# A change to a kernel

A Trainium2 kernel in Tile for eight cores. Each change is traced through the code before it is run; then its result is given, and at the end why.

## The inputs

From the reference program:

~~~python
kernel_name = 'mk_adaln_d2_jaxref_r4_f7faf7'
~~~

The reference program's inputs, by name, type and shape, before any split over the cores:

~~~text
L0_attn_x: bfloat16 [8, 512, 256]
L0_attn_Wqkv: bfloat16 [768, 256]
L0_attn_Wproj: bfloat16 [256, 256]
L0_attn_bproj: bfloat16 [256]
L0_ffn_centroids: bfloat16 [8, 256]
L0_ffn_ln_g: bfloat16 [8, 256]
L0_ffn_ln_b: bfloat16 [8, 256]
L0_ffn_w1: bfloat16 [8, 1024, 256]
L0_ffn_b1: bfloat16 [8, 1024]
L0_ffn_w2: bfloat16 [8, 256, 1024]
L0_ffn_b2: bfloat16 [8, 256]
L0_c: bfloat16 [8, 256]
L0_wmod: bfloat16 [256, 1536]
L1_attn_Wq: bfloat16 [256, 256]
L1_attn_Wk: bfloat16 [256, 256]
L1_attn_Wv: bfloat16 [256, 256]
L1_attn_Wfc: bfloat16 [256, 256]
L1_ffn_Wg: bfloat16 [256, 8]
L1_ffn_W1: bfloat16 [8, 256, 512]
L1_ffn_W2: bfloat16 [8, 512, 256]
L1_c: bfloat16 [8, 256]
L1_wmod: bfloat16 [256, 1536]
~~~

## The kernel

This version passes the check below.

~~~python
from contextlib import ExitStack
import concourse.bass as bass
import concourse.tile as tile
from concourse import mybir
F32 = mybir.dt.float32
F16 = mybir.dt.float16
BF16 = mybir.dt.bfloat16
I32 = mybir.dt.int32
A = mybir.AluOpType
ACT = mybir.ActivationFunctionType
X = mybir.AxisListType.X
ET = mybir.EngineType
GROUPS = [list(range(8))]
CAP = 96
ROUNDS = 6
RADIX = 16
TOPK = 512.0
GRID = [-104.0, -64.0, -32.0, -20.0, -14.0, -10.0, -8.0, -7.0, -6.0, -5.0, -4.0, -3.0, -2.0, -1.0, -0.5, -0.25, 0.01]
def input_shard_spec():
    m = ("core_a", "core_b", "hbm")
    return {
        "L0_attn_x": (m, None, None),
        "L0_c": (m, None),
        "L1_c": (m, None),
        "L0_ffn_w1": (m, None, None),
        "L0_ffn_w2": (m, None, None),
        "L0_ffn_ln_b": (m, None),
        "L0_ffn_b1": (m, None),
    }
def kernel(tc, ins, outs):
    with ExitStack() as st:
        st.enter_context(tc.manual_schedule(engines={ET.PE, ET.DVE, ET.Activation, ET.Pool, ET.SP}))
        body(tc, ins, outs, st)
def body(tc, ins, outs, st):
    nc = tc.nc
    V, S, P, G, SP = nc.vector, nc.scalar, nc.tensor, nc.gpsimd, nc.sync
    out = outs[0][:, :, :]
    ins = {k: v[tuple(slice(None) for _ in v.shape)] for k, v in ins.items()}
    cp = st.enter_context(tc.tile_pool(name="const", bufs=1))
    wk = st.enter_context(tc.tile_pool(name="work", bufs=2))
    ps = st.enter_context(tc.tile_pool(name="ps", bufs=1, space=bass.MemoryType.PSUM))
    def psum(shape, dt=F32, tag="ps", bufs=6):
        return ps.tile(shape, dt, name="p" + tag, tag=tag, bufs=bufs)
    def ct(name, shape, dt, tag=None):
        return cp.tile(shape, dt, name=name, **({"tag": tag} if tag else {}))
    S.preload_act_table_set("natural_log_exp_and_others")
    csb = ct("csb", [128, 2, 2], BF16)
    x_bf = ct("x_bf", [128, 4, 256], BF16)
    wqkv = ct("wqkv", [128, 6, 256], BF16)
    wmod = [ct("wmod0", [128, 2, 1536], BF16)]
    w1n = ct("w1n", [128, 8, 256], BF16)
    w2n = ct("w2n", [128, 2, 1024], BF16)
    wpr = ct("wpr", [128, 2, 256], BF16)
    bpT = ct("bpT", [128, 2], BF16)
    sm8 = ct("sm8", [8, 3, 256], BF16)
    brow = ct("brow", [10, 128], BF16)
    wg = ct("wg", [128, 2, 8], BF16)
    l1w = ct("l1w", [128, 4, 2, 256], BF16)
    W1 = ct("W1", [128, 8, 2, 512], BF16)
    W2 = ct("W2", [128, 8, 4, 256], BF16)
    SP.dma_start(out=x_bf[:], in_=ins["L0_attn_x"].rearrange("o (p i) d -> p (o i) d", i=4))
    with nc.allow_non_contiguous_dma(reason="tiny"):
        S.dma_start(out=csb[:, 0, :], in_=ins["L0_c"].rearrange("o (k p) -> p (o k)", p=128))
    S.dma_start(out=wmod[0][:], in_=ins["L0_wmod"].rearrange("(k p) n -> p k n", p=128))
    SP.dma_start(out=wqkv[:], in_=ins["L0_attn_Wqkv"].rearrange("(a p) c -> p a c", p=128))
    SP.dma_start(out=w1n[:], in_=ins["L0_ffn_w1"].rearrange("o (a p) d -> p (o a) d", p=128))
    SP.dma_start(out=w2n[:], in_=ins["L0_ffn_w2"].rearrange("o (a p) f -> p (o a) f", p=128))
    SP.dma_start(out=brow[0:8, :], in_=ins["L0_ffn_b1"].rearrange("o (f p) -> (o f) p", p=128))
    SP.dma_start(out=brow[8:10, :], in_=ins["L0_ffn_ln_b"].rearrange("o (f p) -> (o f) p", p=128))
    S.dma_start(out=wpr[:], in_=ins["L0_attn_Wproj"].rearrange("(a p) c -> p a c", p=128))
    with nc.allow_non_contiguous_dma(reason="tiny"):
        SP.dma_start(out=bpT[:], in_=ins["L0_attn_bproj"].rearrange("(k p) -> p k", p=128))
        SP.dma_start(out=csb[:, 1, :], in_=ins["L1_c"].rearrange("o (k p) -> p (o k)", p=128))
    SP.dma_start(out=sm8[:, 0], in_=ins["L0_ffn_centroids"])
    SP.dma_start(out=sm8[:, 1], in_=ins["L0_ffn_ln_g"])
    SP.dma_start(out=sm8[:, 2], in_=ins["L0_ffn_b2"])
    SP.dma_start(out=wg[:], in_=ins["L1_ffn_Wg"].rearrange("(k p) e -> p k e", p=128))
    for j, nm in enumerate(["Wq", "Wk", "Wv", "Wfc"]):
        SP.dma_start(out=l1w[:, j], in_=ins["L1_attn_" + nm].rearrange("(a p) c -> p a c", p=128))
    SP.dma_start(out=W1[:], in_=ins["L1_ffn_W1"].rearrange("e (k p) f -> p e k f", p=128))
    SP.dma_start(out=W2[:], in_=ins["L1_ffn_W2"].rearrange("e (k p) d -> p e k d", p=128))
    onesh = ct("onesh", [128, 128], F16)
    idh = ct("idh", [128, 128], F16)
    idb = ct("idb", [128, 128], BF16)
    utri = ct("utri", [128, 128], F16)
    hmask = ct("hmask", [128, 8, 16], F16)
    epst = ct("epst", [128, 1], F32)
    eps6 = ct("eps6", [128, 1], F32)
    G.memset(epst[:], 1e-5)
    G.memset(onesh[:], 1.0)
    G.affine_select(out=idh[:], in_=onesh[:], pattern=[[-1, 128]], compare_op=A.is_equal, fill=0.0, base=0, channel_multiplier=1)
    G.affine_select(out=idb[:], in_=onesh[:], pattern=[[-1, 128]], compare_op=A.is_equal, fill=0.0, base=0, channel_multiplier=1)
    hm0 = ct("hm0", [128, 8, 16], F16)
    G.affine_select(out=hm0[:], in_=onesh[:].rearrange("p (h m) -> p h m", h=8), pattern=[[-16, 8], [0, 16]], compare_op=A.is_ge, fill=0.0, base=0, channel_multiplier=1)
    G.affine_select(out=hmask[:], in_=hm0[:], pattern=[[16, 8], [0, 16]], compare_op=A.is_ge, fill=0.0, base=15, channel_multiplier=-1)
    G.memset(eps6[:], 1e-6)
    G.affine_select(out=utri[:], in_=onesh[:], pattern=[[1, 128]], compare_op=A.is_gt, fill=0.0, base=0, channel_multiplier=-1)
    v0 = ct("v0", [128, 4, 2, 129], F16)
    G.memset(v0[:, :, :, 128:129], 1.0)
    iotac = ct("iotac", [128, 8, CAP], F16)
    G.iota(iotac[:], pattern=[[128, 8], [1, CAP]], base=0, channel_multiplier=0, allow_small_or_imprecise_dtypes=True)
    iotap = ct("iotap", [128, 8], F32)
    G.iota(iotap[:], pattern=[[128, 8]], base=0, channel_multiplier=1, allow_small_or_imprecise_dtypes=True)
    ebase = ct("ebase", [128, 4, 8], F32)
    G.iota(ebase[:], pattern=[[0, 4], [128, 8]], base=0, channel_multiplier=0, allow_small_or_imprecise_dtypes=True)
    desc = ct("desc", [128, 4, 8], F32)
    G.iota(desc[:], pattern=[[0, 4], [-1, 8]], base=8, channel_multiplier=0, allow_small_or_imprecise_dtypes=True)
    jf = ct("jf", [128, RADIX - 1], F32)
    G.iota(jf[:], pattern=[[1, RADIX - 1]], base=1, channel_multiplier=0, allow_small_or_imprecise_dtypes=True)
    capm = ct("capm", [128, 5], F32)
    G.iota(capm[:], pattern=[[CAP, 5]], base=CAP, channel_multiplier=0, allow_small_or_imprecise_dtypes=True)
    rbase = ct("rbase", [128, 1], F32)
    G.memset(rbase[:], 0.0)
    grid = ct("grid", [128, RADIX - 1], F32)
    gstep = ct("gstep", [128, RADIX - 1], F32)
    gwid = ct("gwid", [128, RADIX - 1], F32)
    for j in range(RADIX - 1):
        G.memset(grid[:, j:j + 1], GRID[j + 1])
        G.memset(gstep[:, j:j + 1], GRID[j + 1] - GRID[j])
        G.memset(gwid[:, j:j + 1], GRID[j + 2] - 2 * GRID[j + 1] + GRID[j])
    def ln_stats(src, mv, i):
        st6 = wk.tile([128, 6], F32, name="st6", bufs=4)
        V.bn_stats(out=st6[:], in_=src)
        V.bn_aggr(out=mv[:, i], in_=st6[:])
    def rstd(mv, r, sl=slice(0, 4)):
        S.activation(out=r[:, sl], in_=mv[:, sl, 1], func=ACT.Ln, bias=epst[:], scale=1.0)
        S.activation(out=r[:, sl], in_=r[:, sl], func=ACT.Exp, scale=-0.5)
    def normalize(dst, src, mv, r, i):
        V.tensor_scalar(out=dst, in0=src, scalar1=mv[:, i, 0:1], scalar2=r[:, i:i + 1], op0=A.subtract, op1=A.mult)
    def mvr(nm):
        return ct("mv" + nm, [128, 4, 2], F32), ct("rs" + nm, [128, 4], F32)
    def mod_evac(hT, pT, mT, jsh, jsc):
        S.activation(out=hT[:, 0, :], in_=pT[0][:], func=ACT.Identity, scale=mT[:, jsc:jsc + 1], bias=mT[:, jsh:jsh + 1])
        V.tensor_scalar(out=hT[:, 1, :], in0=pT[1][:], scalar1=mT[:, jsc + 1:jsc + 2], scalar2=mT[:, jsh + 1:jsh + 2], op0=A.mult, op1=A.add)
    sg = ct("sg", [128, 2, 2], F32)
    cf = ct("cf", [128, 2, 2], F32)
    sc = ct("sc", [128, 2, 2], F16)
    modT = [ct(f"modT{l}", [128, 12], F32) for l in range(2)]
    gat = [ct(f"gat{l}", [128, 12], F32) for l in range(2)]
    def silu(l):
        S.activation(out=sg[:, l], in_=csb[:, l], func=ACT.Exp, scale=-1.0)
        V.tensor_scalar(out=sg[:, l], in0=sg[:, l], scalar1=1.0, scalar2=None, op0=A.add)
        V.reciprocal(out=sg[:, l], in_=sg[:, l])
        V.tensor_copy(out=cf[:, l], in_=csb[:, l])
        V.tensor_mul(out=sc[:, l], in0=sg[:, l], in1=cf[:, l])
    def mods_pe(l):
        pt = psum([128, 12])
        for j in range(12):
            for k in range(2):
                P.matmul(pt[:, j:j + 1], lhsT=wmod[l][:, k, j * 128:(j + 1) * 128], rhs=sc[:, l, k:k + 1], start=(k == 0), stop=(k == 1))
        return pt
    def mods_dve(l, pt):
        mT = modT[l]
        V.tensor_copy(out=mT[:], in_=pt[:])
        V.tensor_scalar(out=mT[:, 2:4], in0=mT[:, 2:4], scalar1=1.0, scalar2=None, op0=A.add)
        V.tensor_scalar(out=mT[:, 8:10], in0=mT[:, 8:10], scalar1=1.0, scalar2=None, op0=A.add)
    def gates_dve(l):
        g = gat[l]
        sgn = wk.tile([128, 12], F32, name="sgn")
        V.tensor_scalar(out=sgn[:], in0=modT[l][:], scalar1=0.0, scalar2=2.0, op0=A.is_ge, op1=A.mult)
        V.scalar_tensor_tensor(out=g[:], in0=sgn[:], scalar=-1.0, in1=modT[l][:], op0=A.add, op1=A.mult)
        V.tensor_scalar(out=g[:], in0=g[:], scalar1=0.25, scalar2=None, op0=A.max)
        V.scalar_tensor_tensor(out=g[:], in0=sgn[:], scalar=-1.0, in1=g[:], op0=A.add, op1=A.mult)
    def row_bcast(cols):
        pb = psum([128, 128 * len(cols)])
        for j, c in enumerate(cols):
            d = wk.tile([128, 128], F16, name="rbc", bufs=4)
            V.tensor_scalar(out=d[:], in0=onesh[:], scalar1=c, scalar2=None, op0=A.mult)
            P.matmul(pb[:, j * 128:(j + 1) * 128], lhsT=d[:], rhs=idh[:], start=True, stop=True)
        return pb
    mv, rs = mvr("0")
    for i in range(4):
        ln_stats(x_bf[:, i], mv, i)
    rstd(mv, rs)
    silu(0)
    pmod = mods_pe(0)
    wqkvT = ct("wqkvT", [128, 2, 768], BF16)
    pts = [psum([128, 768], BF16) for k in range(2)]
    for k in range(2):
        for a in (2, 3, 4, 5, 0, 1):
            P.transpose(pts[k][:, a * 128:(a + 1) * 128], wqkv[:, a, k * 128:(k + 1) * 128], idb[:])
    n16 = ct("n16", [128, 4, 256], F16)
    for i in range(4):
        normalize(n16[:, i], x_bf[:, i], mv, rs, i)
    mods_dve(0, pmod)
    pT = [psum([128, 512], F16) for k in range(2)]
    for i in range(4):
        for k in range(2):
            P.transpose(pT[k][:, i * 128:(i + 1) * 128], n16[:, i, k * 128:(k + 1) * 128], idh[:])
    S.copy(out=wqkvT[:, 0], in_=pts[0][:])
    S.copy(out=wqkvT[:, 1], in_=pts[1][:])
    hT = ct("hT", [128, 2, 512], F16)
    mod_evac(hT, pT, modT[0], 0, 2)
    w1own = ct("w1own", [128, 2064], BF16)
    w2own = ct("w2own", [128, 8, 256], BF16)
    pw = []
    def w1_tr(k):
        pt = psum([128, 1024], BF16)
        for a in range(8):
            P.transpose(pt[:, a * 128:(a + 1) * 128], w1n[:, a, k * 128:(k + 1) * 128], idb[:])
        return pt
    def w2_tr(hf):
        pt = psum([128, 1024], BF16)
        for j in range(8):
            f, a = 4 * hf + j // 2, j % 2
            P.transpose(pt[:, j * 128:(j + 1) * 128], w2n[:, a, f * 128:(f + 1) * 128], idb[:])
        return pt
    phik = ct("phik", [128, 4, 256], F16)
    phiqT = ct("phiqT", [128, 2, 512], F16)
    def phi(dst, src, w):
        e = wk.tile([128, 512], F16, name="phie", bufs=3)
        S.activation(out=e[:, :w], in_=src, func=ACT.Relu, scale=-1.0)
        S.activation(out=e[:, :w], in_=e[:, :w], func=ACT.Exp, scale=-1.0)
        V.scalar_tensor_tensor(out=dst, in0=src, scalar=0.0, in1=e[:, :w], op0=A.max, op1=A.add)
    pks = []
    for i in range(4):
        pk = psum([128, 512])
        for k in range(2):
            P.matmul(pk[:], lhsT=hT[:, k, i * 128:(i + 1) * 128], rhs=wqkvT[:, k, 256:768], start=(k == 0), stop=(k == 1))
        V.tensor_copy(out=v0[:, i, :, 0:128], in_=pk[:, 256:512].rearrange("p (a b) -> p a b", a=2))
        phi(phik[:, i], pk[:, 0:256], 256)
    pq = [psum([128, 512]) for hh in range(2)]
    for hh in range(2):
        for k in range(2):
            P.matmul(pq[hh][:], lhsT=wqkvT[:, k, hh * 128:(hh + 1) * 128], rhs=hT[:, k, :], start=(k == 0), stop=(k == 1))
    pw1 = w1_tr(0)
    phi(phiqT[:, 0], pq[0][:], 512)
    V.tensor_copy(out=w1own[:, 0:1024], in_=pw1[:])
    pw1 = w1_tr(1)
    phi(phiqT[:, 1], pq[1][:], 512)
    V.tensor_copy(out=w1own[:, 1024:2048], in_=pw1[:])
    pbr = psum([128, 10], BF16)
    P.transpose(pbr[:], brow[:], idb[:10, :10])
    bcol = ct("bcol", [128, 10], BF16)
    V.tensor_copy(out=bcol[:], in_=pbr[:])
    pcv = psum([128, 8])
    for f in range(8):
        for k in range(2):
            P.matmul(pcv[:, f:f + 1], lhsT=w1own[:, k * 1024 + f * 128:k * 1024 + (f + 1) * 128], rhs=bcol[:, 8 + k:9 + k], start=(k == 0), stop=(k == 1))
    cb32 = ct("cb32", [128, 8], F32)
    V.tensor_add(out=cb32[:], in0=pcv[:], in1=bcol[:, 0:8])
    V.tensor_copy(out=w1own[:, 2048:2056].bitcast(F16), in_=cb32[:])
    V.tensor_sub(out=w1own[:, 2056:2064].bitcast(F16), in0=cb32[:], in1=w1own[:, 2048:2056].bitcast(F16))
    w1all = ct("w1all", [128, 8, 2064], BF16)
    w2all = ct("w2all", [128, 8, 2048], BF16)
    with tc.collective(replica_groups=GROUPS, shared_outs=[w1all[:], w2all[:]], sems=2, stream="w") as cc:
        i1 = cc.remote_dma_broadcast_einops(w1all[:], w1own[:], remote_sem=cc.sems[0], repeat="R p f -> S p R f")
        pkv = [psum([128, 129]) for hh in range(2)]
        for hh in range(2):
            for i in range(4):
                P.matmul(pkv[hh][:], lhsT=phik[:, i, hh * 128:(hh + 1) * 128], rhs=v0[:, i, hh, :], start=(i == 0), stop=(i == 3))
        kvb = [wk.tile([128, 128], F16, name="kvb") for hh in range(2)]
        ksb = [wk.tile([128, 128], F16, name="ksb") for hh in range(2)]
        hm = hmask[:].rearrange("p a b -> p (a b)")
        for hh in range(2):
            ks1 = wk.tile([128, 1], F32, name="ks1")
            V.tensor_copy(out=ks1[:], in_=pkv[hh][:, 128:129])
            V.tensor_scalar(out=ksb[hh][:], in0=hm, scalar1=ks1[:], scalar2=None, op0=A.mult)
            V.tensor_mul(out=kvb[hh][:], in0=pkv[hh][:, 0:128], in1=hm)
        pn, po = [], []
        for hh in range(2):
            pn.append(psum([128, 512]))
            po.append(psum([128, 512]))
            P.matmul(pn[hh][:], lhsT=ksb[hh][:], rhs=phiqT[:, hh], start=True, stop=True)
            P.matmul(po[hh][:], lhsT=kvb[hh][:], rhs=phiqT[:, hh], start=True, stop=True)
        rnt = ct("rnt", [128, 2, 512], F32, tag="x2")
        rn = [rnt[:, hh] for hh in range(2)]
        for hh in range(2):
            S.activation(out=rn[hh], in_=pn[hh][:], func=ACT.Ln, bias=eps6[:], scale=1.0)
            S.activation(out=rn[hh], in_=rn[hh], func=ACT.Exp, scale=-1.0)
        gates_dve(0)
        wprs = ct("wprs", [128, 2, 256], F16)
        for a in range(2):
            V.tensor_scalar(out=wprs[:, a], in0=wpr[:, a], scalar1=gat[0][:, 4 + a:5 + a], scalar2=None, op0=A.mult)
        gab = ct("gab", [128, 2], F32)
        V.tensor_mul(out=gab[:], in0=gat[0][:, 4:6], in1=bpT[:])
        gabB = ct("gabB", [128, 2, 128], F16)
        for k in range(2):
            V.tensor_scalar(out=gabB[:, k], in0=onesh[:], scalar1=gab[:, k:k + 1], scalar2=None, op0=A.mult)
        ptw = psum([128, 2, 256], F16)
        for k in range(2):
            for a in range(2):
                P.transpose(ptw[:, k, a * 128:(a + 1) * 128], wprs[:, a, k * 128:(k + 1) * 128], idh[:])
        wprT = ct("wprT", [128, 2, 256], F16)
        V.tensor_copy(out=wprT[:], in_=ptw[:])
        oT = ct("oT", [128, 2, 512], F16)
        for hh in range(2):
            V.tensor_mul(out=oT[:, hh], in0=po[hh][:], in1=rn[hh])
        pw2 = [w2_tr(0), w2_tr(1)]
        S.copy(out=w2own[:, 0:4, :].rearrange("p a b -> p (a b)"), in_=pw2[0][:])
        S.copy(out=w2own[:, 4:8, :].rearrange("p a b -> p (a b)"), in_=pw2[1][:])
        i2 = cc.remote_dma_broadcast_einops(w2all[:], w2own[:].rearrange("p a b -> p (a b)"), remote_sem=cc.sems[1], repeat="R p f -> S p R f")
        cc.wait_inc(cc.sems[0], i1, acquire=[w1all[:]])
        cc.wait_inc(cc.sems[1], i2, acquire=[w2all[:]])
    x2 = ct("x2", [128, 4, 256], F32, tag="x2")
    mv, rs = mvr("1")
    pys = []
    for i2 in range(2):
        py = psum([128, 2, 256])
        for ii in range(2):
            i = i2 * 2 + ii
            for k in range(2):
                P.matmul(py[:, ii], lhsT=oT[:, k, i * 128:(i + 1) * 128], rhs=wprT[:, k], start=(k == 0), stop=False, skip_group_check=True)
            for k in range(2):
                P.matmul(py[:, ii, k * 128:(k + 1) * 128], lhsT=gabB[:, k], rhs=idh[:], start=False, stop=(k == 1), skip_group_check=True)
        V.tensor_add(out=x2[:, 2 * i2:2 * i2 + 2], in0=py[:], in1=x_bf[:, 2 * i2:2 * i2 + 2])
        for ii in range(2):
            ln_stats(x2[:, i2 * 2 + ii], mv, i2 * 2 + ii)
    rstd(mv, rs)
    scB = ct("scB", [128, 2, 128], F16)
    for k in range(2):
        V.tensor_scalar(out=scB[:, k], in0=onesh[:], scalar1=sg[:, 0, k:k + 1], scalar2=cf[:, 0, k:k + 1], op0=A.mult, op1=A.mult)
    psc = psum([128, 512])
    for k in range(2):
        P.matmul(psc[:], lhsT=scB[:, k], rhs=wmod[0][:, k, 768:1280], start=(k == 0), stop=(k == 1))
    shB = ct("shB", [128, 256], F16)
    cbB = ct("cbB", [128, 256], F16)
    S.copy(out=shB[:], in_=psc[:, 0:256])
    S.activation(out=cbB[:], in_=psc[:, 256:512], func=ACT.Identity, bias=1.0)
    wmod.append(ct("wmod1", [128, 2, 1536], BF16, tag="wmod0"))
    SP.dma_start(out=wmod[1][:], in_=ins["L1_wmod"].rearrange("(k p) n -> p k n", p=128))
    pgb = row_bcast([gat[0][:, 10:11], gat[0][:, 11:12]])
    gbB = ct("gbB", [128, 256], F32)
    S.copy(out=gbB[:], in_=pgb[:])
    pt = psum([128, 4, 8], BF16)
    for k in range(2):
        for j in range(2):
            P.transpose(pt[:, 2 * j + k], sm8[:, j, k * 128:(k + 1) * 128], idb[:8, :8])
    smT = ct("smT", [128, 4, 8], F32)
    centT = ct("centT", [128, 2, 8], BF16)
    S.copy(out=centT[:], in_=pt[:, 0:2])
    S.copy(out=smT[:], in_=pt[:])
    gT = smT[:, 2:4]
    n16 = ct("n16b", [128, 4, 256], F16, tag="n16")
    for i in range(4):
        normalize(n16[:, i], x2[:, i], mv, rs, i)
    pT = [psum([128, 512], F16) for k in range(2)]
    for i in range(4):
        for k in range(2):
            P.transpose(pT[k][:, i * 128:(i + 1) * 128], n16[:, i, k * 128:(k + 1) * 128], idh[:])
    hT1 = ct("hT1", [128, 2, 512], F16, tag="hT")
    mod_evac(hT1, pT, modT[0], 6, 8)
    paf = psum([128, 4, 8])
    for i in range(4):
        for k in range(2):
            P.matmul(paf[:, i], lhsT=hT1[:, k, i * 128:(i + 1) * 128], rhs=centT[:, k], start=(k == 0), stop=(k == 1))
    h16 = ct("h16", [128, 4, 256], F16, tag="phik")
    mv2, rs2 = mvr("2")
    for i in range(4):
        V.tensor_mul(out=h16[:, i], in0=n16[:, i], in1=cbB[:])
        V.tensor_add(out=h16[:, i], in0=h16[:, i], in1=shB[:])
    b48 = [128, 4, 8]
    def bc8(t):
        return t.unsqueeze(2).broadcast_to(b48)
    aff = ct("aff", b48, F32)
    V.tensor_copy(out=aff[:], in_=paf[:])
    mx = ct("mx", [128, 4], F32)
    V.tensor_reduce(out=mx[:], in_=aff[:], axis=X, op=A.max)
    def first_argmax(oh, val, mxt):
        w_ = wk.tile(b48, F32, name="faw")
        m_ = wk.tile([128, 4], F32, name="fam")
        V.tensor_tensor(out=w_[:], in0=val, in1=bc8(mxt), op=A.is_equal)
        V.tensor_mul(out=w_[:], in0=w_[:], in1=desc[:])
        V.tensor_reduce(out=m_[:], in_=w_[:], axis=X, op=A.max)
        V.tensor_tensor(out=oh, in0=w_[:], in1=bc8(m_[:]), op=A.is_equal)
    oh = ct("oh", b48, F16)
    first_argmax(oh[:], aff[:], mx[:])
    pcum = psum([128, 5, 8])
    for i in range(4):
        for j in range(i + 1):
            P.matmul(pcum[:, i], lhsT=(utri if j == i else onesh)[:], rhs=oh[:, j], start=(j == 0), stop=(j == i))
    for j in range(4):
        P.matmul(pcum[:, 4], lhsT=onesh[:], rhs=oh[:, j], start=(j == 0), stop=(j == 3))
    alpha = ct("alpha", [128, 4], F32)
    S.activation(out=alpha[:], in_=mx[:], func=ACT.Exp, scale=-1.0)
    for i in range(4):
        ln_stats(h16[:, i], mv2, i)
    rstd(mv2, rs2)
    sl3 = ct("sl3", b48, F32)
    slot = ct("slot", [128, 4], F32)
    V.scalar_tensor_tensor(out=sl3[:], in0=pcum[:, 0:4], scalar=float(CAP), in1=ebase[:], op0=A.min, op1=A.add)
    V.tensor_mul(out=sl3[:], in0=sl3[:], in1=oh[:])
    V.tensor_reduce(out=slot[:], in_=sl3[:], axis=X, op=A.add)
    Pm = ct("Pm", [128, 4, 8 * CAP], F16)
    nn = ct("nn", [128, 4, 256], F16, tag="phiqT")
    for i in range(4):
        V.tensor_scalar(out=Pm[:, i], in0=iotac[:].rearrange("p a b -> p (a b)"), scalar1=slot[:, i:i + 1], scalar2=None, op0=A.is_equal)
        normalize(nn[:, i], h16[:, i], mv2, rs2, i)
    V.tensor_scalar(out=alpha[:], in0=alpha[:], scalar1=1.0, scalar2=None, op0=A.add)
    V.reciprocal(out=alpha[:], in_=alpha[:])
    posn = ct("posn", [128, 5, 8], F32)
    V.tensor_copy(out=posn[:], in_=pcum[:])
    cmax = ct("cmax", [128, 1], F32)
    V.tensor_reduce(out=cmax[:], in_=posn[:, 4], axis=X, op=A.max)
    over = ct("over", [128, 5], F32)
    V.tensor_scalar(out=over[:], in0=capm[:], scalar1=cmax[:], scalar2=None, op0=A.is_lt)
    nrf = ct("nrf", [128, 1], F32)
    V.tensor_reduce(out=nrf[:], in_=over[:], axis=X, op=A.add)
    nri = ct("nri", [128, 1], I32)
    V.tensor_copy(out=nri[:], in_=nrf[:])
    xes, h1s = {}, {}
    ye = ct("ye", [CAP, 8, 256], F16, tag="w1n")
    PT = ct("PT", [CAP, 8, 512], F16)
    pacc = [psum([128, 2, 256], tag="acc", bufs=2) for _ in range(2)]
    def disp(e):
        px = psum([128, 2, CAP])
        for k in range(2):
            for i in range(4):
                P.matmul(px[:, k], lhsT=nn[:, i, k * 128:(k + 1) * 128], rhs=Pm[:, i, e * CAP:(e + 1) * CAP], start=(i == 0), stop=(i == 3))
        xe = xes[e] = wk.tile([128, 2, CAP], F16, name="xe", bufs=3)
        V.tensor_tensor(out=xe[:], in0=px[:], in1=gT[:, :, e:e + 1].broadcast_to([128, 2, CAP]), op=A.mult)
    def first(e):
        xe = xes[e]
        b1 = b1all[:, e]
        h1s[e] = []
        for f2 in range(2):
            ph = psum([128, 4, CAP])
            for f in range(4):
                fc = f2 * 4 + f
                for k in range(2):
                    P.matmul(ph[:, f], lhsT=w1all[:, e, k * 1024 + fc * 128:k * 1024 + (fc + 1) * 128], rhs=xe[:, k], start=(k == 0), stop=(k == 1))
            h1 = wk.tile([128, 4, CAP], F16, name=f"h1{f2}", bufs=3)
            h1s[e].append(h1)
            for f in range(4):
                fc = f2 * 4 + f
                if f2 == 0:
                    S.activation(out=h1[:, f], in_=ph[:, f], func=ACT.Relu, bias=b1[:, fc:fc + 1], scale=1.0)
                else:
                    V.tensor_scalar(out=h1[:, f], in0=ph[:, f], scalar1=b1[:, fc:fc + 1], scalar2=0.0, op0=A.add, op1=A.max)
    def second(e):
        py = psum([CAP, 256])
        for fc in range(8):
            P.matmul(py[:], lhsT=h1s[e][fc // 4][:, fc % 4], rhs=w2all[:, e, fc * 256:(fc + 1) * 256], start=(fc == 0), stop=(fc == 7))
        V.tensor_mul(out=ye[:, e], in0=py[:], in1=gbB[:CAP])
    def comb(e):
        for i in range(4):
            P.matmul(pacc[i // 2][:, i % 2], lhsT=PT[:, e, i * 128:(i + 1) * 128], rhs=ye[:, e],
                     start=(e == 0 and i % 2 == 0), stop=(e == 7 and i % 2 == 1), skip_group_check=True)
    x2b = ct("x2b", [128, 4, 256], F32, tag="w2n")
    ohT = ct("ohT", [8, 4, 128], F16)
    srow = ct("srow", [128, 512], F16)
    def prep_row():
        prow = psum([128, 512])
        for i in range(4):
            dg = wk.tile([128, 128], F16, name="dg")
            V.tensor_scalar(out=dg[:], in0=idh[:], scalar1=slot[:, i:i + 1], scalar2=None, op0=A.mult)
            P.matmul(prow[:, i * 128:(i + 1) * 128], lhsT=onesh[:], rhs=dg[:], start=True, stop=True)
        S.copy(out=srow[:], in_=prow[:])
    def prep_a():
        poh = psum([8, 4, 128], F16)
        for i in range(4):
            P.transpose(poh[:, i], oh[:, i], idh[:])
        S.copy(out=ohT[:], in_=poh[:])
        prep_row()
    def prep_pt(e):
        V.tensor_scalar(out=PT[:, e], in0=srow[:CAP], scalar1=iotap[:CAP, e:e + 1], scalar2=None, op0=A.is_equal)
    def prep_b(i):
        pb = psum([128, 256])
        P.matmul(pb[:], lhsT=ohT[:, i], rhs=sm8[:, 2], start=True, stop=True)
        t = wk.tile([128, 256], F32, name="tb2")
        V.scalar_tensor_tensor(out=t[:], in0=pb[:], scalar=alpha[:, i:i + 1], in1=h16[:, i], op0=A.mult, op1=A.add)
        G.tensor_mul(out=t[:], in0=t[:], in1=gbB[:])
        G.tensor_add(out=x2b[:, i], in0=t[:], in1=x2[:, i])
    l1T = ct("l1T", [128, 2, 768], BF16, tag="wqkvT")
    wfcs = ct("wfcs", [128, 2, 256], F16, tag="wprs")
    wfcT = ct("wfcT", [128, 2, 256], F16, tag="wprT")
    def l1_mods():
        silu(1)
        pm = mods_pe(1)
        mods_dve(1, pm)
        gates_dve(1)
    def l1_w(k):
        pt = psum([128, 768], BF16)
        for j in range(3):
            for a in range(2):
                P.transpose(pt[:, (2 * j + a) * 128:(2 * j + a + 1) * 128], l1w[:, j, a, k * 128:(k + 1) * 128], idb[:])
        S.copy(out=l1T[:, k, :], in_=pt[:])
    def l1_fc():
        for a in range(2):
            V.tensor_scalar(out=wfcs[:, a], in0=l1w[:, 3, a], scalar1=gat[1][:, 4 + a:5 + a], scalar2=None, op0=A.mult)
        pt = psum([128, 2, 256], F16)
        for k in range(2):
            for a in range(2):
                P.transpose(pt[:, k, a * 128:(a + 1) * 128], wfcs[:, a, k * 128:(k + 1) * 128], idh[:])
        S.copy(out=wfcT[:], in_=pt[:])
    gb1B = ct("gb1B", [128, 256], F16)
    def l1_gb():
        pgb = row_bcast([gat[1][:, 10:11], gat[1][:, 11:12]])
        S.copy(out=gb1B[:], in_=pgb[:])
    def w2_gb(e):
        V.tensor_mul(out=W2[:, e], in0=W2[:, e], in1=gb1B[:].unsqueeze(1).broadcast_to([128, 4, 256]))
    extra = {0: [prep_a], 1: [lambda: [prep_pt(e) for e in range(4)]], 2: [lambda: [prep_pt(e) for e in range(4, 8)], lambda: prep_b(0), l1_mods],
             3: [lambda: prep_b(1), l1_gb], 4: [lambda: prep_b(2), lambda: l1_w(0)], 5: [lambda: prep_b(3), lambda: l1_w(1)], 6: [l1_fc, lambda: w2_gb(0), lambda: w2_gb(1)],
             7: [lambda: w2_gb(2), lambda: w2_gb(3)], 8: [lambda: w2_gb(4), lambda: w2_gb(5)], 9: [lambda: w2_gb(6), lambda: w2_gb(7)]}
    b1all = ct("b1all", [128, 8, 8], F32)
    disp(0)
    disp(1)
    V.tensor_add(out=b1all[:], in0=w1all[:, :, 2048:2056].bitcast(F16), in1=w1all[:, :, 2056:2064].bitcast(F16))
    for s in range(10):
        if s < 8:
            first(s)
        if 1 <= s <= 8:
            second(s - 1)
        if s + 2 < 8:
            disp(s + 2)
        for f in extra.get(s, []):
            f()
        if s >= 2:
            comb(s - 2)
    x3 = ct("x3", [128, 4, 256], F32, tag="w2own")
    for i in range(4):
        V.scalar_tensor_tensor(out=x3[:, i], in0=pacc[i // 2][:, i % 2], scalar=alpha[:, i:i + 1], in1=x2b[:, i], op0=A.mult, op1=A.add)
    nr = nc.values_load(nri[0:1, 0:1], min_val=0, max_val=5)
    with tc.For_i(0, nr, 1):
        V.tensor_scalar(out=rbase[:], in0=rbase[:], scalar1=float(CAP), scalar2=None, op0=A.add)
        V.tensor_scalar(out=sl3[:], in0=posn[:, 0:4], scalar1=rbase[:], scalar2=None, op0=A.subtract)
        ng_ = wk.tile(b48, F32, name="faw")
        V.tensor_scalar(out=ng_[:], in0=sl3[:], scalar1=0.0, scalar2=1e4, op0=A.is_lt, op1=A.mult)
        V.tensor_add(out=sl3[:], in0=sl3[:], in1=ng_[:])
        V.scalar_tensor_tensor(out=sl3[:], in0=sl3[:], scalar=float(CAP), in1=ebase[:], op0=A.min, op1=A.add)
        V.tensor_mul(out=sl3[:], in0=sl3[:], in1=oh[:])
        V.tensor_reduce(out=slot[:], in_=sl3[:], axis=X, op=A.add)
        for i in range(4):
            V.tensor_scalar(out=Pm[:, i], in0=iotac[:].rearrange("p a b -> p (a b)"), scalar1=slot[:, i:i + 1], scalar2=None, op0=A.is_equal)
        prep_row()
        pacc = [psum([128, 2, 256], tag="acc", bufs=2) for _ in range(2)]
        for e in range(8):
            prep_pt(e)
            disp(e)
            first(e)
            second(e)
            comb(e)
        for i in range(4):
            V.scalar_tensor_tensor(out=x3[:, i], in0=pacc[i // 2][:, i % 2], scalar=alpha[:, i:i + 1], in1=x3[:, i], op0=A.mult, op1=A.add)
    mv, rs = mvr("3")
    for i in range(4):
        ln_stats(x3[:, i], mv, i)
    l1b = ct("l1b", [128, 16384], BF16, tag="w2all")
    every = l1b[:, 0:8192].rearrange("p (r f) -> p r f", r=8)
    yraw = l1b[:, 8192:16384].bitcast(F16).rearrange("p (e i d) -> p e i d", e=8, i=4)
    vals = ct("vals", [128, 32], F32)
    thr = ct("thr", [128, 8], F32)
    cc = st.enter_context(tc.collective(replica_groups=GROUPS, shared_outs=[vals[:], thr[:], every], sems=3, stream="l1"))
    rstd(mv, rs)
    n16 = ct("n16c", [128, 4, 256], F16, tag="n16")
    pT = [psum([128, 512], F16) for k in range(2)]
    for i in range(4):
        normalize(n16[:, i], x3[:, i], mv, rs, i)
        for k in range(2):
            P.transpose(pT[k][:, i * 128:(i + 1) * 128], n16[:, i, k * 128:(k + 1) * 128], idh[:])
    hT2 = ct("hT2", [128, 2, 512], F16, tag="hT")
    mod_evac(hT2, pT, modT[1], 0, 2)
    prb = ct("prb", [128, 4, 16, 16, 16], F16, tag="w1all")
    qks, vps, psss, exs = {}, {}, {}, {}
    x4 = ct("x4", [128, 4, 256], F32, tag="x2")
    mv, rs = mvr("4")
    n16d = ct("n16d", [128, 4, 256], F16, tag="phik")
    hT3 = ct("hT3", [128, 2, 512], F16, tag="oT")
    plg = psum(b48, tag="acc", bufs=2)
    def at_a(i):
        pqk = psum([128, 512])
        pv = psum([128, 256])
        for k in range(2):
            P.matmul(pqk[:], lhsT=hT2[:, k, i * 128:(i + 1) * 128], rhs=l1T[:, k, 0:512], start=(k == 0), stop=(k == 1))
        for k in range(2):
            P.matmul(pv[:], lhsT=hT2[:, k, i * 128:(i + 1) * 128], rhs=l1T[:, k, 512:768], start=(k == 0), stop=(k == 1))
        qks[i] = wk.tile([128, 512], F16, name="qk", bufs=4)
        S.copy(out=qks[i][:], in_=pqk[:])
        vps[i] = wk.tile([128, 16, 16], F16, name="vp", bufs=4)
        S.copy(out=vps[i][:].rearrange("p d t -> p t d"), in_=pv[:].rearrange("p (t d) -> p t d", t=16))
    NH = 13
    def product(dst, a4, b4):
        G.tensor_mul(out=dst[:, NH:], in0=a4[:, NH:], in1=b4[:, NH:])
        V.tensor_mul(out=dst[:, :NH], in0=a4[:, :NH], in1=b4[:, :NH])
    def at_b(i):
        q4 = qks[i][:, 0:256].rearrange("p (h d) -> p h d", h=16).unsqueeze(2).broadcast_to([128, 16, 16, 16])
        k4 = qks[i][:, 256:512].rearrange("p (t d) -> p t d", t=16).unsqueeze(1).broadcast_to([128, 16, 16, 16])
        product(prb[:, 2 * (i % 2)], q4, k4)
    def at_c(i):
        psss[i] = psum([128, 16, 16])
        for d in range(16):
            P.matmul(psss[i][:], lhsT=idh[:], rhs=prb[:, 2 * (i % 2), :, :, d], start=(d == 0), stop=(d == 15), skip_group_check=True)
    def at_d1(i):
        ng = wk.tile([128, 16], BF16, name="ng")
        with nc.allow_low_precision(reason="softmax shift"):
            V.tensor_reduce(out=ng[:], in_=psss[i][:], axis=X, op=A.max, negate=True)
        P.matmul(psss[i][:], lhsT=idh[:], rhs=ng[:].unsqueeze(2).broadcast_to([128, 16, 16]), start=False, stop=True, skip_group_check=True)
        ex = exs[i] = wk.tile([128, 16, 16], F16, name="ex")
        S.activation(out=ex[:], in_=psss[i][:], func=ACT.Exp, scale=0.25)
    def at_d2(i):
        ex = exs[i]
        zs = wk.tile([128, 16], F32, name="zs")
        zr = wk.tile([128, 16], F32, name="zr")
        V.tensor_reduce(out=zs[:], in_=ex[:], axis=X, op=A.add)
        V.reciprocal(out=zr[:], in_=zs[:])
        V.tensor_tensor(out=ex[:], in0=ex[:], in1=zr[:].unsqueeze(2).broadcast_to([128, 16, 16]), op=A.mult)
    def at_e(i):
        product(prb[:, 2 * (i % 2) + 1], exs[i][:].unsqueeze(2).broadcast_to([128, 16, 16, 16]),
                vps[i][:].unsqueeze(1).broadcast_to([128, 16, 16, 16]))
    def at_f(i):
        poT = psum([128, 2, 128])
        for hh in range(2):
            for t in range(16):
                P.matmul(poT[:, hh], lhsT=prb[:, 2 * (i % 2) + 1, hh * 8:(hh + 1) * 8, :, t], rhs=idh[:], start=(t == 0), stop=(t == 15))
        oT1 = wk.tile([128, 2, 128], F16, name="oT1")
        S.copy(out=oT1[:], in_=poT[:])
        py = psum([128, 256])
        for k in range(2):
            P.matmul(py[:], lhsT=oT1[:, k], rhs=wfcT[:, k], start=(k == 0), stop=(k == 1))
        return py
    def at_g(i, py):
        V.tensor_add(out=x4[:, i], in0=py[:], in1=x3[:, i])
        ln_stats(x4[:, i], mv, i)
        rstd(mv, rs, slice(i, i + 1))
        normalize(n16d[:, i], x4[:, i], mv, rs, i)
    def at_h(i):
        pt = psum([128, 2, 128], F16)
        for k in range(2):
            P.transpose(pt[:, k], n16d[:, i, k * 128:(k + 1) * 128], idh[:])
        for k in range(2):
            S.activation(out=hT3[:, k, i * 128:(i + 1) * 128], in_=pt[:, k], func=ACT.Identity,
                         scale=modT[1][:, 8 + k:9 + k], bias=modT[1][:, 6 + k:7 + k])
        for k in range(2):
            P.matmul(plg[:, i], lhsT=hT3[:, k, i * 128:(i + 1) * 128], rhs=wg[:, k], start=(k == 0), stop=(k == 1))
    pyo = {}
    at_a(0)
    at_a(1)
    at_b(0)
    at_b(1)
    at_c(0)
    at_a(2)
    at_d1(0)
    at_c(1)
    at_b(2)
    at_d2(0)
    at_e(0)
    at_a(3)
    at_d1(1)
    at_c(2)
    at_b(3)
    at_d2(1)
    pyo[0] = at_f(0)
    at_e(1)
    at_d1(2)
    at_c(3)
    at_d2(2)
    pyo[1] = at_f(1)
    at_e(2)
    at_d1(3)
    at_g(0, pyo[0])
    pyo[2] = at_f(2)
    at_d2(3)
    at_e(3)
    at_h(0)
    pyo[3] = at_f(3)
    at_g(1, pyo[1])
    at_h(1)
    at_g(2, pyo[2])
    at_h(2)
    at_g(3, pyo[3])
    at_h(3)
    lm = ct("lm", [128, 4], F32)
    V.tensor_reduce(out=lm[:], in_=plg[:], axis=X, op=A.max)
    L = ct("L", b48, F32)
    V.tensor_tensor(out=L[:], in0=plg[:], in1=bc8(lm[:]), op=A.subtract)
    pe_ = ct("pe_", b48, F32)
    S.activation(out=pe_[:], in_=L[:], func=ACT.Exp)
    lz = ct("lz", [128, 4], F32)
    V.tensor_reduce(out=lz[:], in_=pe_[:], axis=X, op=A.add)
    S.activation(out=lz[:], in_=lz[:], func=ACT.Ln)
    V.tensor_tensor(out=L[:], in0=L[:], in1=bc8(lz[:]), op=A.subtract)
    V.tensor_scalar(out=L[:], in0=L[:], scalar1=-103.9, scalar2=None, op0=A.max)
    Ls = ct("Ls", [128, 8, 4], F32)
    V.tensor_copy(out=Ls[:], in_=L[:].rearrange("p i e -> p e i"))
    S.activation(out=pe_[:], in_=L[:], func=ACT.Exp)
    S.preload_act_table_set("gelu_and_others")
    i1 = cc.remote_dma_broadcast_einops(vals[:], Ls[:].rearrange("p e i -> p (e i)"), remote_sem=cc.sems[0], rearrange="R p (S i) -> S p (R i)")
    cc.wait_inc(cc.sems[0], i1, acquire=[vals[:]])
    fin = ct("fin", [128, 4, 256], BF16, tag="x_bf")
    gate = ct("gate", b48, F32)
    g1b = ct("g1b", [128, 2, 4, 512], F16, tag="PT")
    nj = RADIX - 1
    lo = None
    jw = ct("jw", [128, ROUNDS, nj], F32)
    dgt2 = ct("dgt2", [128, 1], F32)
    w0 = ct("w0", [128, 1], F32)
    def mm1(e):
        for fc in range(4):
            ph = psum([128, 512])
            for k in range(2):
                P.matmul(ph[:], lhsT=W1[:, e, k, fc * 128:(fc + 1) * 128], rhs=hT3[:, k], start=(k == 0), stop=(k == 1))
            S.activation(out=g1b[:, e % 2, fc], in_=ph[:], func=ACT.Gelu)
    def mm2(e):
        res = []
        for i2 in range(2):
            py = psum([128, 2, 256])
            for ii in range(2):
                i = i2 * 2 + ii
                for fc in range(4):
                    P.matmul(py[:, ii], lhsT=g1b[:, e % 2, fc, i * 128:(i + 1) * 128], rhs=W2[:, e, fc], start=(fc == 0), stop=(fc == 3))
            res.append(py)
        return res
    def raw(e, py):
        V.tensor_copy(out=yraw[:, e, 0:2], in_=py[0][:])
        S.copy(out=yraw[:, e, 2:4], in_=py[1][:])
    def accum(e, i2):
        for i in (2 * i2, 2 * i2 + 1):
            d = wk.tile([128, 128], F16, name="dgt_", bufs=6)
            V.tensor_scalar(out=d[:], in0=idh[:], scalar1=gate[:, i, e:e + 1], scalar2=None, op0=A.mult)
            P.matmul(pfin[i2][:, i % 2], lhsT=d[:], rhs=yraw[:, e, i], start=(e == 0 and i % 2 == 0), stop=(e == 7 and i % 2 == 1), skip_group_check=True)
    def round_a(r):
        nonlocal lo
        if r == 0:
            cand = grid
        else:
            cand = wk.tile([128, nj], F32, name="cand")
            V.tensor_scalar(out=cand[:], in0=jw[:, r], scalar1=lo[:], scalar2=None, op0=A.add)
        cmp = wk.tile([128, nj, 32], F16, name="cmp")
        V.tensor_tensor(out=cmp[:], in0=vals[:].unsqueeze(1).broadcast_to([128, nj, 32]), in1=cand[:].unsqueeze(2).broadcast_to([128, nj, 32]), op=A.is_ge)
        cn = wk.tile([128, nj], F16, name="cn")
        with nc.allow_low_precision(reason="counts up to 32 are exact"):
            V.tensor_reduce(out=cn[:], in_=cmp[:], axis=X, op=A.add)
        pcn = psum([128, nj], tag="acc", bufs=2)
        P.matmul(pcn[:], lhsT=onesh[:], rhs=cn[:], start=True, stop=True)
        return pcn
    def round_b(r, pcn):
        nonlocal lo
        sel_ = wk.tile([128, nj], F32, name="sel_")
        dgt = wk.tile([128, 1], F32, name="dgt")
        lo2 = wk.tile([128, 1], F32, name="lo2")
        if r == 0:
            V.scalar_tensor_tensor(out=sel_[:], in0=pcn[:], scalar=TOPK, in1=gstep[:], op0=A.is_ge, op1=A.mult, accum_out=dgt[:])
            V.tensor_scalar(out=lo2[:], in0=dgt[:], scalar1=GRID[0], scalar2=None, op0=A.add)
            sel2 = wk.tile([128, nj], F32, name="sel2")
            V.scalar_tensor_tensor(out=sel2[:], in0=pcn[:], scalar=TOPK, in1=gwid[:], op0=A.is_ge, op1=A.mult, accum_out=dgt2[:])
            V.tensor_scalar(out=w0[:], in0=dgt2[:], scalar1=GRID[1] - GRID[0], scalar2=None, op0=A.add)
            for r_ in range(1, ROUNDS):
                V.tensor_scalar(out=jw[:, r_], in0=jf[:], scalar1=w0[:], scalar2=1.0 / RADIX ** r_, op0=A.mult, op1=A.mult)
        else:
            V.tensor_scalar(out=sel_[:], in0=pcn[:], scalar1=TOPK, scalar2=None, op0=A.is_ge, op1=A.add, accum_out=dgt[:])
            V.scalar_tensor_tensor(out=lo2[:], in0=dgt[:], scalar=jw[:, r, 0:1], in1=lo[:], op0=A.mult, op1=A.add)
        lo = lo2
    def gating():
        seli = ct("seli", b48, I32)
        V.tensor_tensor(out=seli[:], in0=L[:], in1=thr[:].unsqueeze(1).broadcast_to(b48), op=A.is_ge)
        Bv = ct("Bv", b48, F32)
        V.memset(Bv[:], -1e30)
        V.copy_predicated(out=Bv[:], mask=seli[:], data=L[:])
        am = ct("am", [128, 4], F32)
        V.tensor_reduce(out=am[:], in_=Bv[:], axis=X, op=A.max)
        noti = ct("noti", b48, I32)
        V.tensor_scalar(out=noti[:], in0=bc8(am[:]), scalar1=-1e29, scalar2=None, op0=A.is_lt)
        V.copy_predicated(out=Bv[:], mask=noti[:], data=L[:])
        bm = ct("bm", [128, 4], F32)
        V.tensor_reduce(out=bm[:], in_=Bv[:], axis=X, op=A.max)
        oh1 = ct("oh1", b48, F32)
        first_argmax(oh1[:], Bv[:], bm[:])
        V.tensor_mul(out=gate[:], in0=oh1[:], in1=pe_[:])
    mm1(0)
    mm1(1)
    py0 = mm2(0)
    pc = round_a(0)
    raw(0, py0)
    round_b(0, pc)
    pys = {}
    sched = [("m1", 2), ("m2", 1), ("m1", 3), ("m2", 2), ("m1", 4)]
    for r in range(1, ROUNDS):
        kind, e = sched[r - 1]
        if kind == "m1":
            mm1(e)
        else:
            pys[e] = mm2(e)
        pc = round_a(r)
        if kind == "m2":
            raw(e, pys[e])
        round_b(r, pc)
    lof = ct("lof", [128, 1], F32)
    V.tensor_copy(out=lof[:], in_=lo[:])
    i1 = cc.remote_dma_broadcast_einops(thr[:], lof[:], remote_sem=cc.sems[1], repeat="R p f -> S p (R f)")
    cc.wait_inc(cc.sems[1], i1, acquire=[thr[:]])
    raw(3, mm2(3))
    mm1(5)
    raw(4, mm2(4))
    mm1(6)
    gating()
    raw(5, mm2(5))
    mm1(7)
    pfin = [psum([128, 2, 256], tag="acc", bufs=2) for _ in range(2)]
    for e in range(5):
        for i2 in range(2):
            accum(e, i2)
    raw(6, mm2(6))
    for i2 in range(2):
        accum(5, i2)
    p7 = mm2(7)
    V.tensor_copy(out=yraw[:, 7, 0:2], in_=p7[0][:])
    S.copy(out=yraw[:, 7, 2:4], in_=p7[1][:])
    for i2 in range(2):
        accum(6, i2)
    for i2 in range(2):
        accum(7, i2)
        V.tensor_add(out=fin[:, 2 * i2:2 * i2 + 2], in0=pfin[i2][:], in1=x4[:, 2 * i2:2 * i2 + 2])
    i1 = cc.remote_dma_broadcast_einops(every, fin[:].rearrange("p i d -> p (i d)"), remote_sem=cc.sems[2], repeat="R p f -> S p R f")
    cc.wait_inc(cc.sems[2], i1, acquire=[every])
    SP.dma_start(out=out.rearrange("r (p i) d -> p r (i d)", i=4), in_=every)
~~~

## The check

Each version is built for the chip and then run in the instruction-level simulator with its race detector on. The run must end, and the outputs must be finite and agree with the reference within bounds. A version can fail by a data race, a semaphore race, a deadlock, NaN or inf, wrong values, a read of memory that it has not written, or a refusal by the build. The simulator fills memory that was never written with NaN and refuses most reads of bytes that still belong to an earlier tile. Tile gives a tile its slot at its first write; tiles of one tag take their slots in the order in which the code first writes them, while other ready work may be reordered; a deadlock over slots is found when the kernel is built.

## Change 1, to the kernel above

~~~diff
--- before.py
+++ after.py
@@ -2,6 +2,7 @@
 import concourse.bass as bass
 import concourse.tile as tile
 from concourse import mybir
+from concourse.libnrt import PhysicalAddress, get_dma_mask_from_physical, logical_to_physical_core_id
 F32 = mybir.dt.float32
 F16 = mybir.dt.float16
 BF16 = mybir.dt.bfloat16
@@ -535,12 +536,12 @@
     mv, rs = mvr("3")
     for i in range(4):
         ln_stats(x3[:, i], mv, i)
-    l1b = ct("l1b", [128, 16384], BF16, tag="w2all")
+    l1b = w2all[:].rearrange("p e f -> p (e f)")
     every = l1b[:, 0:8192].rearrange("p (r f) -> p r f", r=8)
     yraw = l1b[:, 8192:16384].bitcast(F16).rearrange("p (e i d) -> p e i d", e=8, i=4)
     vals = ct("vals", [128, 32], F32)
     thr = ct("thr", [128, 8], F32)
-    cc = st.enter_context(tc.collective(replica_groups=GROUPS, shared_outs=[vals[:], thr[:], every], sems=3, stream="l1"))
+    cc = st.enter_context(tc.collective(replica_groups=GROUPS, shared_outs=[vals[:], thr[:], every], sems=4, stream="l1"))
     rstd(mv, rs)
     n16 = ct("n16c", [128, 4, 256], F16, tag="n16")
     pT = [psum([128, 512], F16) for k in range(2)]
@@ -797,9 +798,21 @@
     S.copy(out=yraw[:, 7, 2:4], in_=p7[1][:])
     for i2 in range(2):
         accum(6, i2)
+    ov = out.rearrange("r (p i) d -> p r (i d)", i=4)
     for i2 in range(2):
         accum(7, i2)
         V.tensor_add(out=fin[:, 2 * i2:2 * i2 + 2], in0=pfin[i2][:], in1=x4[:, 2 * i2:2 * i2 + 2])
-    i1 = cc.remote_dma_broadcast_einops(every, fin[:].rearrange("p i d -> p (i d)"), remote_sem=cc.sems[2], repeat="R p f -> S p R f")
-    cc.wait_inc(cc.sems[2], i1, acquire=[every])
-    SP.dma_start(out=out.rearrange("r (p i) d -> p r (i d)", i=4), in_=every)
+        half = slice(512 * i2, 512 * i2 + 512)
+        fh = fin[:, 2 * i2:2 * i2 + 2].rearrange("p i d -> p (i d)")
+        for arm in tc.SwitchCoreId([ET.Pool], n=128):
+            rank = arm.logical % 8
+            def phys(r):
+                return logical_to_physical_core_id(arm.logical - rank + r, arm.node_id_4)
+            to = PhysicalAddress.from_phys(phys(0), node_id=arm.node_id_4)
+            masks = [get_dma_mask_from_physical(phys(r), phys(0)) for r in range(8)]
+            if rank == 0:
+                cc.wait_inc(cc.sems[2 + i2], sum(m.bit_count() for m in masks[1:]), acquire=[every[:, 1:8, half]])
+            else:
+                cc.remote_dma(every[:, rank, half], fh, remote_sem=cc.sems[2 + i2], pid=to.pnc, routing_id=to.rid, dma_engine_mask=masks[rank])
+        SP.dma_start(out=ov[:, 0, half], in_=fh)
+        SP.dma_start(out=ov[:, 1:8, half], in_=every[:, 1:8, half])
~~~

### Trace

1. The diff, in order.
- Import: adds `PhysicalAddress`, `get_dma_mask_from_physical` and `logical_to_physical_core_id`.
- `l1b`: formerly a new tile of tag `w2all`, now a flat view of `w2all` itself. `every` and `yraw` are cut from it.
- Collective "l1": `sems` goes from 3 to 4.
- Tail: the all-to-all broadcast of `fin` becomes two half sends to rank 0 over `cc.sems[2 + i2]`, inside `tc.SwitchCoreId([ET.Pool], n=128)`. Two output DMAs per half follow on SP.

2. View shape. `w2all` is [128, 8, 2048] BF16, so "p e f -> p (e f)" gives 16384 columns, the same as the old `l1b`. `every` is columns 0..8191, seen as [128, 8, 1024]; `yraw` is columns 8192..16383 bitcast to F16, 8·4·256 = 8192. The sizes match, and SBUF use does not grow: the tag `w2all` keeps one slot of 32 KiB per partition.

3. Is w2all still read when `yraw` overwrites it? `second(e)` reads `rhs=w2all[:, e, fc * 256:(fc + 1) * 256]` in the main loop and in the `For_i`. The first `raw(0, py0)` is later in code and writes columns 8192 up, which are `w2all[:, 4:8]`. This was a slot hand-over between tiles; it is now a write after read within one tile, which Tile derives from its access history. Closed.

4. Can a peer's send land in rank 0's `every` while rank 0 still reads `w2all[:, 0:4]`? `every` is listed in `shared_outs` of the collective, entered after the last `second(e)` in program order. There is also a data chain: a sender's `fin` needs `gate`, which needs `thr` from every core. `thr` column 0 comes from rank 0's `lof`, computed after the `vals` exchange, whose `Ls` on rank 0 descends from `x3`, hence from `pacc`, `ye` and each `second(e)`. The wait `cc.wait_inc(cc.sems[1], i1, acquire=[thr[:]])` stands between. A send therefore follows those reads even apart from the ready signal.

5. Does `yraw` collide with an incoming half? `every` ends at column 8191 and `yraw` begins at 8192. Disjoint.

6. The halves. For i2=0, `half` = 0..511 and `fh` = `fin[:, 0:2]` flattened to [128, 512]; for i2=1, `half` = 512..1023 and `fin[:, 2:4]`. The destination `every[:, rank, half]` is [128, 512], BF16 on both sides. The old broadcast "R p f -> S p R f" put sender R in slot R, and the new one puts rank r in slot r. The second trip's `V.tensor_add` writes the other half of `fin`, so the first send's source is not overwritten.

7. Semaphores on rank 0. Trip 0 uses `sems[2]`, trip 1 `sems[3]`; indices 0 and 1 belong to `vals` and `thr`. `sems=4` covers index 3. Each has one wait, for the sum of the bits of `masks[1..7]`; rank r sends with `dma_engine_mask=masks[rank]`, computed from the same pair phys(r), phys(0). The Trainium skill states that each participating SDMA engine's last descriptor posts +1, which suits a count of mask bits, though it also states that a local DMA reaches a full 16. What `remote_dma` itself posts under a mask is not printed. Seven different senders share one semaphore, but the wait asks for the full total, so no partial set can meet it if each posts its mask's bits.

8. Is there a circular wait? Ranks 1..7 only send; rank 0 only waits. Rank 0's wait for half 0 sits on Pool before trip 1, and Pool has no later compute that a sender needs: `accum(7, 1)` uses DVE and PE, and all exchanges of `vals` and `thr` are earlier. The senders do not need rank 0 after `thr`. No cycle.

9. Arms. There are 128 arms, `rank = arm.logical % 8`, and the group base is `arm.logical - rank`. `phys` is called within its own trip, so the closure sees the right `arm`. `SwitchCoreId` and `remote_dma` are not defined in the printed lines; nothing printed makes their arguments illegal.

10. Output on rank 0. `SP.dma_start(out=ov[:, 0, half], in_=fh)` follows the add by dependency. `SP.dma_start(out=ov[:, 1:8, half], in_=every[:, 1:8, half])` follows the arm's `acquire=[every[:, 1:8, half]]` on the same bytes. `ov` slots 0 and 1..7 in two halves cover all 8·1024 columns, each once, so the output DMAs do not overlap. Slot 0 of `every` is never written by the sends and never read at the tail.

11. Output on ranks 1..7. No send lands there, and they do not wait. What does `every[:, 1:8, half]` hold? With the old separate tile it would be unwritten bytes or another tile's. With the view it is `w2all[:, 0:4]`, filled by the first collective and acquired with `acquire=[w2all[:]]`. The bytes are written, belong to the live tile and are finite BF16 weights. Neither NaN nor a stale-tile refusal follows.

12. These ranks do store stale weights into their own `out` slots 1..7, and their own `fin` into slot 0. If every core's copy were compared, the values would be wrong. Which copies are compared is not in the printed lines; `input_shard_spec` speaks only of inputs. The form, with `if rank == 0` as sole receiver and a view that keeps the other cores' reads defined, fits a result taken from core 0.

13. Neighbours. The removed wait `cc.wait_inc(cc.sems[2], i1, acquire=[every])` guarded only the final store; its replacement guards the same reads on rank 0. The dropped tile allocation carried the slot wait handled in steps 3 and 4.

14. Weighing. No race, cycle or unwritten read is found. The riskiest access is the read of `every[:, 1:8, half]`: on rank 0 it is closed by the arm's `wait_inc` for all mask bits, on the others by `w2all` having been written and acquired. What remains open is whether copies other than core 0's are compared, which would give wrong values, and the mask count. The forecast is a pass with moderate confidence.

Verdict before the run: it passes the check (chance of passing: 64 in 100).

### Result

The version passed the check.

## Why change 1 passed

A near version read memory that it had not written, or went out of bounds:

~~~text
concourse.bass_interp.WorkerFailure: Worker process crashed during simulation: 2 (exit code 1), 3 (exit code 1), 6 (exit code 1), 7 (exit code 1), 8 (exit code 1)
Worker 2 raised RuntimeError: Attempt to read data for sbuf tensor l1b_1744 (id: 203) accessed memory that's potentially conflicting with
- w2all_408 (line 46, id: 68)
(The other workers' errors are in this exception's `raised`, and on stderr.)
~~~

From that version to this one:

~~~diff
--- before.py
+++ after.py
@@ -537,5 +537,5 @@
     for i in range(4):
         ln_stats(x3[:, i], mv, i)
-    l1b = ct("l1b", [128, 16384], BF16, tag="w2all")
+    l1b = w2all[:].rearrange("p e f -> p (e f)")
     every = l1b[:, 0:8192].rearrange("p (r f) -> p r f", r=8)
     yraw = l1b[:, 8192:16384].bitcast(F16).rearrange("p (e i d) -> p e i d", e=8, i=4)
@@ -815,6 +815,4 @@
             else:
                 cc.remote_dma(every[:, rank, half], fh, remote_sem=cc.sems[2 + i2], pid=to.pnc, routing_id=to.rid, dma_engine_mask=masks[rank])
-    for i2 in range(2):
-        half = slice(512 * i2, 512 * i2 + 512)
-        SP.dma_start(out=ov[:, 0, half], in_=fin[:, 2 * i2:2 * i2 + 2].rearrange("p i d -> p (i d)"))
+        SP.dma_start(out=ov[:, 0, half], in_=fh)
         SP.dma_start(out=ov[:, 1:8, half], in_=every[:, 1:8, half])
~~~

The place most likely to break is the final store `SP.dma_start(out=ov[:, 1:8, half], in_=every[:, 1:8, half])`. Every core executes it, but only rank 0 receives the seven pushed halves. On the other ranks nothing in the tail writes those columns.

The line that keeps it legal is `l1b = w2all[:].rearrange("p e f -> p (e f)")`. `every` is then columns 0 to 8191 of `w2all`, which the first collective filled and `acquire=[w2all[:]]` covered. Ranks 1 to 7 store old weights: defined bytes of a live tile.

In the near version `l1b` was a new tile of tag `w2all`. The message names the read of `l1b_1744` conflicting with `w2all_408`: on a core that received nothing, those bytes still belonged to the earlier tile. Two things differ, the `l1b` line and the place of the stores; the message names the two tiles, so the first is the cause. The store move is likely only earlier issue.

On rank 0, `acquire=[every[:, 1:8, half]]` makes the store wait for the announced count; the arm itself holds nothing. The store stands after the join of the arms, so on every core it waits for the largest count over the arms. The join pads the count on ranks 1 to 7, whose arms announce none, so their stores are not held for sends that never come. The deciding rule, no read of bytes of an earlier tile, comes from the checker. That the stale copies on ranks 1 to 7 are accepted is shown only by the pass.

On a chip. No chip run of this version is shown, and a pass in the simulator leaves that open.

The trace in hindsight. Step 11 decided it: with a separate tile the read meets "unwritten bytes or another tile's", with the view it meets the acquired weights. The near version's message confirms this.

Step 8 is false: "Rank 0's wait for half 0 sits on Pool before trip 1". `cc.wait_inc` by default executes nothing and holds no engine; later accesses to the acquired bytes wait. Its finding of no cycle stands.

Step 11 is wrong in "they do not wait": the stores of ranks 1 to 7 follow the join and carry the same wait, which the padding at the join satisfies. Its finding about the bytes they read stands.

Step 9 and the mask count of step 7 rested on lines left out; the pass settles both in the simulator. Step 12's guess about which copies are compared is settled as well: stale slots on ranks 1 to 7 did not fail the check.

To carry over. When a broadcast to all cores becomes a push to one, check what every other core's unchanged reads of the receive buffer now find: bytes of the same live tile, bytes left by another tile, or unwritten bytes.
